# A change to a kernel

A Trainium2 kernel in raw Bass. Each change is traced through the code before it is run; then its result is given, and at the end why.

## The inputs

From the reference program:

~~~python
kernel_name = 'mk_perceiver_d1_seqx_r8_0be8db'
~~~

The reference program's inputs, by name, type and shape:

~~~text
x: float32 [1, 64, 512]
ctx_4096: float32 [1, 6272, 512]
L0_xattn_Wq: float32 [512, 4096]
L0_xattn_bq: float32 [4096]
L0_xattn_Wkv: float32 [512, 2048]
L0_xattn_bkv: float32 [2048]
L0_xattn_Wo: float32 [4096, 512]
L0_xattn_bo: float32 [512]
L0_attn_codes_attn: int32 [4, 512, 512]
L0_attn_scales_attn: float32 [4, 512, 8]
L0_attn_codes_gu: int32 [2, 1792, 512]
L0_attn_scales_gu: float32 [2, 1792, 8]
L0_attn_codes_down: int32 [512, 1792]
L0_attn_scales_down: float32 [512, 28]
L0_attn_lora_A_h: float32 [6, 16, 512]
L0_attn_lora_A_down: float32 [16, 1792]
L0_attn_lora_B_attn: float32 [4, 512, 16]
L0_attn_lora_B_gu: float32 [2, 1792, 16]
L0_attn_lora_B_down: float32 [512, 16]
L0_ffn_W_base: float32 [512, 512]
L0_ffn_b_base: float32 [512]
L0_ffn_enc0: float32 [32, 512]
L0_ffn_enc1: float32 [8, 512]
L0_ffn_coefs0: float32 [3, 512, 32]
L0_ffn_coefs1: float32 [3, 512, 8]
L0_ffn_mask0: bool [3, 512, 32]
L0_ffn_mask1: bool [3, 512, 8]
~~~

## The kernel

This version passes the check below. Parts that the changes do not touch are left out, as marked.

~~~python
from contextlib import ExitStack
import numpy as np
import concourse.bass as bass
from concourse import mybir
ALU = mybir.AluOpType
ACT = mybir.ActivationFunctionType
AX_X = mybir.AxisListType.X
F32 = mybir.dt.float32
F32R = mybir.dt.float32r
I32 = mybir.dt.int32
U16 = mybir.dt.uint16
U8 = mybir.dt.uint8
BF16 = mybir.dt.bfloat16
P = 128
HID = 512
KT = HID // P
TOK = 64
KEYS = 6272
D = 128
# ... lines 20 to 24 left out
CT = 7
CHUNK = CT * P
NCH = KEYS // CHUNK
HALF = CHUNK // 2
SCALE = float(1.0 / np.sqrt(D))
FFN = 1792
FT = FFN // P
RANK = 16
R0, R1, NEXP = 32, 8, 3
RR = R0 + R1
# ... lines 35 to 39 left out
TW = 512
# ... lines 41 to 45 left out
LINES = lines_above() + lines_below()
# ... lines 47 to 49 left out
NT = ATT_TILES + GU_TILES + FT
EXTRA = NT - NCH * NKV
PIECE = CHUNK // 4
# ... lines 53 to 63 left out
def perceiver_block(nc, x, ctx_t, wq, bq, wkv, bk, bv, wo, bo, codes, scales, lora_a, lora_a_down, lora_b,
                    lora_b_down, w_base, b_base, enc, coefs, mask, fourier, ident_in, out):
    with ExitStack() as top:
        def sem(name):
            return top.enter_context(nc.semaphore(name))
# ... lines 69 to 76 left out
        ident = sb(top, "ident", [P, P], F32)
# ... lines 78 to 93 left out
def whole(nc, ctx_t, x, wq, bq, wkv, bk, bv, codes, scales, weights, wo, bo, lora_a, lora_a_down, lora_b, lora_b_down,
          w_base, b_base, enc, coefs, mask, fourier, ident_in, out, ident, acc, denom, mins, bk_sb, bv_sb, wkv_hi,
          wkv_lo, q_hi, q_lo, even_hi, even_lo, where, sem, sb, psum):
    with ExitStack() as st:
        ctx_st = sb(st, "ctx_st", [P, PIECE], F32)
        ctx_hi = [even_hi, sb(st, "ctx_odd_hi", [P, KT, CHUNK], F32R)]
        ctx_lo = [even_lo, sb(st, "ctx_odd_lo", [P, KT, CHUNK], F32R)]
        v_hi = sb(st, "v_hi", [P, CT, 2 * D], F32R)
        v_lo = sb(st, "v_lo", [P, CT, 2 * D], F32R)
        k_hi = sb(st, "k_hi", [P, CHUNK], F32R)
# ... lines 104 to 112 left out
        scale = sb(st, "scale", [P, TW], F32)
# ... lines 114 to 117 left out
        p_s = psum(st, "p_s", [P, 2, 512])
# ... lines 119 to 133 left out
        NB = NCH * NKV
# ... lines 135 to 144 left out
        RING_ODD = 6
        WB = RING_ODD + 4 * (NKV // 2)
        WO_SLOTS = NH // 2
        SLOTS = (NH + NT - EXTRA) // 2 + KT // 2
        ITEMS = SLOTS + KT // 2
        GU_FIRST = ATT_TILES
        GU_PAIRS = GU_COLS // 2
        GU_STEPS = GU_PAIRS + 1
        LAST = GU_COLS - 1
        UPPER = slice(TOK, 2 * TOK)
        LOWER = slice(0, TOK)
        FOUR = range(WO_SLOTS + 3 * KT // 2, WO_SLOTS + 3 * KT // 2 + KT // 2)
        AHEAD = ((0, 3), (3, 6), (6, 9), (9, 12), (12, 14), (14, 16), (16, 18), (18, 22))
        SUMMED = range(WO_SLOTS, WO_SLOTS + 3 * KT // 2)
# ... lines 159 to 174 left out
        cm = over("cm", [P, KT, NEXP, RR], "ctx_odd_hi", RING_ODD * 2 * TW * 4 + 4 * TW)
        ws = over("ws", [P, KT, RR], "ctx_odd_hi", RING_ODD * 2 * TW * 4)
        mk = nc.alloc_sbuf_tensor_at("mk", [P, KT, NEXP, RR], U8, offset=where["ctx_st"] + 384)
        ring_odd = over("ring_odd", [P, RING_ODD, 2, TW], "ctx_odd_hi")
        extra = over("extra_tiles", [P, EXTRA, TW], "ctx_odd_hi", RING_ODD * 2 * TW * 4)
        ring_hi = over("ring_hi", [P, KT, 2 * NKV * D], "wkv_hi")
        ring_lo = over("ring_lo", [P, KT, 2 * NKV * D], "wkv_lo")
        def place_in_turn(place, tensors):
            got, skip = [], 0
            for name, shape in tensors:
# ... lines 185 to 208 stand in the diff
        w_in = [sem(f"w_in{i}") for i in range(WB)]
        w_used, small_in, late_in = sem("w_used"), sem("small_in"), sem("late_in")
        rows_in, gated_in = sem("rows_in"), sem("gated_in")
# ... lines 212 to 218 left out
        first_rounded, first_split = sem("first_rounded"), sem("first_split")
        wkv_in = [sem(f"wkv_in{w}") for w in range(NKV)]
        wkv_rounded, wkv_split, cleared = sem("wkv_rounded"), sem("wkv_split"), sem("cleared")
# ... lines 222 to 234 stand in the diff
            if m < RING_ODD:
                return ring_odd[:, m].rearrange("p t (b c) -> p (t b) c", b=2)
            pair, which = divmod(m - RING_ODD, 4)
            slab = ring_hi if which % 2 == 0 else ring_lo
            first = (which // 2 * NKV + 2 * pair) * D
            return slab[:, :, first:first + 2 * D]
        def tile_of(n, j):
            return tile_quarters(n)[:, 2 * j:2 * j + 2]
        def as_quarters(bank):
            return bank.rearrange("p (b c) -> p b c", b=2)
# ... lines 245 to 250 left out
        def tile_source(n, j):
            if n < WO_SLOTS:
                return wo[2 * n + j]
            if n in FOUR:
                return fourier[:, 2 * (n - FOUR[0]) + j]
            if n >= SLOTS:
                return w_base[:, 2 * (n - SLOTS) + j]
            return weights[tile_number(n, j)]
# ... lines 259 to 264 stand in the diff
        def step(name):
            if name not in names:
                names[name] = sem(name)
            return names[name]
        block = st.enter_context(nc.Block())
        @block.sync
        def _(sp):
            def load_ctx(s, piece, first=False):
                if not first:
                    sp.wait_ge(ctx_split, PIECES * (s - 1) + piece)
                k, q = piece // 4, piece % 4
                sp.dma_start(ctx_st[:], ctx_t[s, k, :, q * PIECE:(q + 1) * PIECE]).then_inc(ctx_in, 16)
            def codes_of(n, first=False):
                if not first:
                    sp.wait_ge(code_narrow, n)
                sp.dma_start(code[:], codes[n]).then_inc(code_in, 16)
            def scales_of(n, first=False):
                if not first:
                    sp.wait_ge(scaled, n)
                for b in range(2):
                    sp.dma_start(scale[b * QBLK:(b + 1) * QBLK, :],
                                 scales[n, b].partition_broadcast(QBLK)).then_inc(scale_in, 16)
            def load_slot(n):
                if n >= WB:
                    old = n - WB
                    if old in SUMMED:
                        sp.wait_ge(step("qkv_summed"), max(1, old - SUMMED[0] - KT + 1))
                    else:
                        sp.wait_ge(w_used, old + 1 if old < SUMMED[0] else old + 1 - len(SUMMED))
                if WO_SLOTS <= n < SLOTS and n not in FOUR:
                    sp.wait_ge(weight_out, 16 * (tile_number(n, 1) + 1))
                for j in range(2):
                    sp.dma_start(tile_of(n, j), as_quarters(tile_source(n, j))).then_inc(w_in[n % WB], 16)
            def tile_out(n):
                sp.wait_ge(scaled, n + 1)
                sp.dma_start(weights[n], slots[:, 3, :]).then_inc(weight_out, 16)
            def ring_slots(h):
                first, end = AHEAD[h]
                freed = (end - 1 - RING_ODD) // 4
                if freed < 0:
                    sp.wait_ge(kv_psum, k_use(NCH - 2, NKV - 2, 1) + 1)
                else:
                    sp.wait_ge(kv_psum, k_use(NCH - 1, 2 * freed, 1) + 1)
                for n in range(first, end):
                    load_slot(n)
            def load_wq(h):
                if h >= 2:
                    sp.wait_ge(q_psum, h - 1)
                sp.dma_start(wq_sb[h % 2][:], wq[:, :, h * TW:(h + 1) * TW]).then_inc(wq_in[h % 2], 16)
            def load_wkv(w):
                sp.dma_start(wkv_piece(wkv_raw, w), wkv_piece(wkv, w)).then_inc(wkv_in[w], 16)
            sp.dma_start(x_in_sb[:], x).then_inc(x_in, 16)
            sp.dma_start(ident[:], ident_in).then_inc(x_in, 16)
            load_wq(0)
            for k in range(KT):
                sp.dma_start(ctx_raw[:, k], ctx_t[0, k]).then_inc(first_in[k], 16)
                if k == 1:
                    for dst, src in ((bq_sb, bq), (bk_sb, bk), (bv_sb, bv)):
                        sp.dma_start(dst[:], src).then_inc(vecs_in, 16)
# ... lines 324 to 332 left out
            def chunk(s, last):
                piece = 0
                for pair in range(NKV // 2):
# ... lines 336 to 356 left out
                    if last and pair == 0:
                        for dst, src in ((co, coefs), (mk, mask)):
                            sp.dma_start(dst[:], src).then_inc(coef_in, 16)
# ... lines 360 to 366 left out
                    if end:
                        ring_slots(2 * pair + 1)
                        for dst, src in rows:
                            sp.dma_start(dst, src).then_inc(rows_in, 16)
                        for dst, src in smalls:
                            sp.dma_start(dst, src).then_inc(small_in, 16)
                        sp.wait_ge(scores_psum, 4 * NB)
                        for dst, src in gateds:
                            sp.dma_start(dst, src).then_inc(gated_in, 16)
# ... lines 376 to 387 left out
            sp.wait_ge(pt_psum, 4 * NB)
            for slot in range(WB + 6, SLOTS):
                load_slot(slot)
                if slot == WB + 12:
                    scales_of(NB + 1)
            for dst, src in late:
                sp.dma_start(dst, src).then_inc(late_in, 16)
# ... lines 395 to 402 stand in the diff
                n, k = PIECES * (s - 1) + piece, piece // 4
                keys = slice(piece % 4 * PIECE, (piece % 4 + 1) * PIECE)
                wait_apart(pool, ctx_rounded, n + 1, pool_passed)
                nc.gpsimd.tensor_tensor(ctx_lo[half][:, k, keys], ctx_st[:], ctx_hi[half][:, k, keys].bitcast(F32),
                                        ALU.subtract).then_inc(ctx_split, 1)
            def narrow(n, first=False):
                wait_apart(pool, code_in, 16 * (n + 1), pool_passed)
                if not first:
# ... lines 411 to 413 left out
            def line(j, slot):
                nc.gpsimd.tensor_scalar(slots[:, slot, :], code16[:], LINES[j][0], LINES[j][1], ALU.mult,
                                        ALU.add).then_inc(pool_lines, 1)
            def first_lines(n, first=False):
# ... lines 418 to 422 left out
                if not first:
                    wait_apart(pool, weight_out, 16 * min(n, NB), pool_passed)
# ... lines 425 to 428 left out
            def join(n):
                wait_apart(pool, merged, 6 * n + 6, pool_passed)
                nc.gpsimd.tensor_tensor(slots[:, 0, :], slots[:, 0, :], slots[:, 4, :], ALU.subtract).then_inc(joined, 1)
                wait_apart(pool, scale_in, 32 * (n + 1), pool_passed)
                wait_apart(pool, joined, n + 1, pool_passed)
                if n == NB:
                    wait_apart(pool, w_used, WO_SLOTS + len(FOUR), pool_passed)
                place = slots[:, 3, :] if n < NB else extra[:, n - NB, :]
                nc.gpsimd.tensor_tensor(place, slots[:, 0, :], scale[:], ALU.mult).then_inc(scaled, 1)
            def sum_coefs():
# ... lines 439 to 441 left out
                nc.gpsimd.tensor_tensor(cm[:], cm[:], co[:], ALU.mult).then_inc(masked, 1)
                wait_apart(pool, masked, 2, pool_passed)
                nc.gpsimd.tensor_tensor(ws[:], cm[:, :, 0, :], cm[:, :, 1, :], ALU.add).then_inc(masked, 1)
                wait_apart(pool, masked, 3, pool_passed)
                nc.gpsimd.tensor_tensor(ws[:], ws[:], cm[:, :, 2, :], ALU.add).then_inc(summed, 1)
            def add_rowsum(i, h):
                wait_apart(pool, alpha_ready, i + 1, pool_passed)
                nc.gpsimd.tensor_tensor(denom[:, h, :], denom[:, h, :], alpha[:, h % 4, :], ALU.mult).then_inc(
# ... lines 450 to 452 left out
                nc.gpsimd.tensor_tensor(denom[:, h, :], denom[:, h, :], rowsum[:, h % 4, :], ALU.add).then_inc(
# ... lines 454 to 461 left out
            nc.gpsimd.tensor_tensor(add_idents[:], ident[:, 0:TOK], ident[:, TOK:P], ALU.add).then_inc(idents_added, 1)
            narrow(0, True)
            first_lines(0, True)
            def chunk(s, par, last):
                piece = 0
                for pair in range(NKV // 2):
# ... lines 468 to 489 left out
                    if end:
                        wait_apart(pool, rows_in, 16 * len(rows), pool_passed)
                        nc.gpsimd.tensor_tensor(x_bo[:], x_sb[:], bo_sb[:], ALU.add).then_inc(step("x_bo"), 1)
                        nc.gpsimd.memset(la[:, :, 5 * RANK:6 * RANK], 0.0).then_inc(step("la_apart"), 1)
# ... lines 494 to 512 left out
        def _(pe):
# ... lines 514 to 556 left out
            def scores(i, h, kuse, static):
                if i < NKV:
                    pe.wait_ge(q_split, h + 1)
                for c in range(2):
                    pe.wait_ge(kv_split, kuse + c + 1)
                    for r in range(RT):
                        bank = p_s[:, r, 0:HALF] if c == 0 else p_kv[:, k_bank((h - 1) % NKV, r), 0:HALF]
# ... lines 564 to 585 left out
            def prev_values(s, h):
# ... lines 587 to 592 left out
                    pe.wait_ge(o_out, i)
                d = slice((hp % 2) * D, (hp % 2 + 1) * D)
                for t in range(CT):
                    m = split_matmuls(nc, p_o[:, 0:ROWS], v_hi[:, t, d], v_lo[:, t, d], pt_hi[:, t], pt_lo[:, t],
# ... lines 597 to 616 stand in the diff
                m.then_inc(step(name), 1)
            wo_psum, qkv_psum, down_psum = pb[WO_BANK], pb[QKV_BANK], pb[DOWN_BANK]
            def turn_attention(h):
                pe.wait_ge(divided, h + 1)
                if h >= 2:
                    pe.wait_ge(attn_t, h - 1)
                for r in range(RT):
# ... lines 624 to 636 stand in the diff
                    stream(wo_psum, [ot[:, h, (g + j) * TOK:(g + j + 1) * TOK] for j in range(2)], h + g == 0,
                           h == NKV - 1 and g == G - 2)
            def block_work(s, h, half, first, last):
                i = NKV * s + h
                first = first and h == 0
                last = last and h == NKV - 1
                kuse = 0 if first else k_use(s, h, 0) - 2 - (CT if h % 2 == 0 else 0)
                scores(i, h, kuse, first)
                if not first:
                    prev_values(s, h)
                if last:
                    pe.wait_ge(scores_out, 4 * NB)
# ... lines 649 to 724 left out
            turn_attention(6)
            turn_output(NB - 1)
            project_out(6)
# ... lines 728 to 769 stand in the diff
                pe.wait_ge(step("h_ready"), c + 1)
                if c >= 2:
                    pe.wait_ge(step("h_t"), c - 1)
                for j in range(2 if c < GU_PAIRS else 1):
                    m = nc.tensor.transpose(pb[c % 2][:, j * P:(j + 1) * P], gate[:, c % 2, 4, j * P:(j + 1) * P],
                                            ident[:])
                m.then_inc(step("h_turned"), 1)
            def gated_pair(c):
                bank = pb[GU_BANKS[c % 2]]
                if c == 0:
                    pe.wait_ge(gated_in, 16 * len(gateds))
# ... lines 781 to 787 stand in the diff
                        col = (2 * c + i) * 2 * P
                        m = nc.tensor.matmul(bank[HALVES[i], j * 2 * P:(j + 1) * 2 * P], e_small[:, 1 + j],
                                             lb_gu[:, j, col:col + 2 * P], start=False, stop=(j == 1))
                m.then_inc(step("gu_psum"), 1)
            def gated_last():
                bank = pb[GU_BANKS[GU_PAIRS % 2]]
# ... lines 794 to 802 stand in the diff
                                             tile[:, :, i * P:(i + 1) * P], start=(k == 0), stop=False)
                    if k % 2 == 1:
                        m.then_inc(w_used, 1)
                for j in range(2):
                    for i in range(2):
                        col = LAST * 2 * P + i * P
                        m = nc.tensor.matmul(bank[HALVES[i], j * P:(j + 1) * P], e_small[:, 1 + j],
                                             lb_gu[:, j, col:col + P], start=False, stop=(j == 1))
# ... lines 811 to 822 left out
            for n in range((FT - EXTRA) // 2):
                pe.wait_ge(step("h_t"), n // 2 + 1)
                stream(down_psum, [ht[:, 2 * n + j] for j in range(2)], n == 0)
                if n == 2:
                    turn_gated(GU_PAIRS)
            low_down(0, FT - EXTRA)
            pe.wait_ge(step("h_t"), GU_STEPS)
# ... lines 830 to 851 stand in the diff
                act.wait_ge(kv_psum, use + 1)
                nc.scalar.activation(dst, src, ACT.Identity, bias=0.0 if bias is None else bias).then_inc(kv_rounded, 1)
            def round_keys(use, bank, nh, c):
                round_kv(use, k_hi[:, c * HALF:(c + 1) * HALF], p_kv[:, bank, 0:HALF], bk_sb[:, nh:nh + 1])
            def round_values(s, h, t):
                round_kv(v_use(s, h, t), v_hi[:, t], p_kv[:, v_bank(h, t), 0:2 * D])
            def round_probs(i, c):
                act.wait_ge(pt_psum, 4 * i + c + 1)
                n = min(2, CT - 2 * c)
                nc.scalar.activation(pt_hi[:, 2 * c:2 * c + n, :].rearrange("p t q -> p (t q)"),
                                     p_t[:, c % 2, 0:n * ROWS], ACT.Copy).then_inc(pt_rounded, 1)
            def output_out(i):
                act.wait_ge(o_psum, i + 1)
                nc.scalar.activation(o_t[:], p_o[:, 0:ROWS], ACT.Copy).then_inc(o_out, 1)
            def round_ctx(s, h, par, q, last):
# ... lines 867 to 873 left out
                nc.scalar.activation(ctx_hi[1 - par][:, piece // 4, keys], ctx_st[:], ACT.Copy).then_inc(ctx_rounded, 1)
            def lines(n, first=False):
# ... lines 876 to 878 left out
                for k, (j, slot) in enumerate(ACT_LINES):
                    nc.scalar.activation(slots[:, slot, :], code16[:], ACT.Identity, bias=offsets[:, k:k + 1],
                                         scale=LINES[j][0]).then_inc(act_lines, 1)
            def load_table(function, place):
                nc.scalar.activation(spare[:, place:place + 1], ident[:, 0:1], function)
            def root(n):
                act.wait_ge(step("variance"), n + 1)
                nc.scalar.activation(mv[:, n, 3:4], mv[:, n, 2:3], ACT.Sqrt).then_inc(step("deviation"), 1)
# ... lines 887 to 892 left out
            def query_out(h):
# ... lines 894 to 896 left out
                nc.scalar.activation(q_part[:], p_o[:], ACT.Copy).then_inc(q_out, 1)
            def round_first(k):
                act.wait_ge(first_in[k], 16)
                nc.scalar.activation(even_hi[:, k], ctx_raw[:, k], ACT.Copy).then_inc(first_rounded, 1)
            def round_wkv(w):
                act.wait_ge(wkv_in[w], 16)
                nc.scalar.activation(wkv_piece(wkv_hi, w), wkv_piece(wkv_raw, w), ACT.Copy).then_inc(wkv_rounded, 1)
            def block_work(s, h, half, first, last):
# ... lines 905 to 911 left out
                for r in range(RT):
                    nc.scalar.activation(probs[:, r, :], probs[:, r, :], ACT.Exp, bias=mins[:, h, r, now:now + 1],
                                         scale=-1.0, accum_out=rowsum[:, par, r:r + 1]).then_inc(exp_ready, 1)
# ... lines 915 to 980 left out
            output_out(NB - 1)
            divide(NKV - 1)
            lines(NB)
# ... lines 984 to 990 stand in the diff
                w = 2 * P if c < GU_PAIRS else P
                act.wait_ge(step("gu_psum"), c + 1)
                if c >= 2:
                    act.wait_ge(step("one_plus"), c - 1)
                nc.scalar.activation(gate[:, c % 2, 0, 0:w], pb[GU_BANKS[c % 2]][:, 0:w], ACT.Exp,
# ... lines 996 to 1001 stand in the diff
                dve.wait_ge(kv_rounded, use + 1)
                if bias is None:
                    nc.vector.tensor_tensor(dst, src, hi.bitcast(F32), ALU.subtract).then_inc(kv_split, 1)
                else:
                    nc.vector.scalar_tensor_tensor(dst, src, bias, hi.bitcast(F32), ALU.add,
                                                   ALU.subtract).then_inc(kv_split, 1)
            def split_keys(use, bank, nh, c):
                keys = slice(c * HALF, (c + 1) * HALF)
                split_kv(use, k_lo[:, keys], p_kv[:, bank, 0:HALF], k_hi[:, keys], bk_sb[:, nh:nh + 1])
            def split_probs(i, c):
                dve.wait_ge(pt_rounded, 4 * i + c + 1)
                n = min(2, CT - 2 * c)
                nc.vector.tensor_tensor(pt_lo[:, 2 * c:2 * c + n, :].rearrange("p t q -> p (t q)"),
                                        p_t[:, c % 2, 0:n * ROWS],
                                        pt_hi[:, 2 * c:2 * c + n, :].rearrange("p t q -> p (t q)").bitcast(F32),
                                        ALU.subtract).then_inc(pt_split, 1)
# ... lines 1018 to 1025 left out
            def score_stats(i, h, half):
                now = 0 if half else 3
                for c in range(2):
                    for r in range(RT):
                        bank = p_s[:, r, 0:HALF] if c == 0 else p_kv[:, k_bank((h - 1) % NKV, r), 0:HALF]
                        dve.wait_ge(scores_psum, 4 * i + 2 * c + r + 1)
                        nc.vector.tensor_scalar(probs[:, r, c * HALF:(c + 1) * HALF], bank, -SCALE, None,
                                                ALU.mult, ALU.min,
                                                accum_out=mins[:, h, r, 1 + c:2 + c]).then_inc(scores_out, 1)
# ... lines 1035 to 1038 left out
                nc.vector.tensor_tensor(drop, mins[:, h, :, now], mins[:, h, :, 3 - now], ALU.subtract).then_inc(
                    max_ready, 1)
            def larger(slot, other):
                nc.vector.tensor_tensor(slots[:, slot, :], slots[:, slot, :], slots[:, other, :], ALU.max).then_inc(merged, 1)
# ... lines 1043 to 1045 left out
            def merge(n, k):
                if k == 0:
                    dve.wait_ge(pool_lines, 4 * n + 1)
                    dve.wait_ge(act_lines, 4 * n + 2)
                    larger_or_zero(0, 1)
                elif k == 1:
                    dve.wait_ge(pool_lines, 4 * n + 3)
                    larger(2, 3)
                elif k == 2:
                    dve.wait_ge(merged, 6 * n + 2)
                    larger(0, 2)
                elif k == 3:
                    dve.wait_ge(act_lines, 4 * n + 4)
                    larger_or_zero(4, 5)
                elif k == 4:
                    dve.wait_ge(pool_lines, 4 * n + 4)
                    larger(6, 1)
                else:
                    dve.wait_ge(merged, 6 * n + 5)
                    larger(4, 6)
# ... lines 1066 to 1068 left out
            def attention_t(h):
                dve.wait_ge(attn_turned, h + 1)
                nc.vector.tensor_scalar(ot[:, h, :], pb[h % 2][:, 0:ROWS], bv_sb[:, h:h + 1], None,
                                        ALU.add).then_inc(attn_t, 1)
# ... lines 1073 to 1075 left out
            def sum_q_k(n):
                q, k = WO_SLOTS + n, WO_SLOTS + pairs + n
                for p in (q, k):
                    dve.wait_ge(w_in[p % WB], 32 * (p // WB + 1))
                nc.vector.tensor_tensor(sum_quarters(n), tile_quarters(q), tile_quarters(k),
                                        ALU.add).then_inc(step("q_k_summed"), 1)
            def sum_v(n):
                p = WO_SLOTS + 2 * pairs + n
                dst = sum_quarters(n)
# ... lines 1085 to 1107 stand in the diff
                    step("copied"), 1)
            def finish_query(h):
                dve.wait_ge(q_turned, h + 1)
                if h >= 1:
                    dve.wait_ge(q_split, h)
                nc.vector.tensor_tensor(q_f[:].rearrange("p (g t) -> p g t", g=G),
                                        p_ot[:, ROWS:2 * ROWS].rearrange("p (g t) -> p g t", g=G),
                                        bq_sb[:, G * h:G * h + G].unsqueeze(2).broadcast_to([P, G, TOK]),
                                        ALU.add).then_inc(q_biased, 1)
# ... lines 1117 to 1119 left out
                nc.vector.tensor_tensor(q_lo[:, h], q_f[:], q_hi[:, h].bitcast(F32), ALU.subtract).then_inc(q_split, 1)
            def split_first(k):
                dve.wait_ge(first_rounded, k + 1)
                nc.vector.tensor_tensor(even_lo[:, k], ctx_raw[:, k], even_hi[:, k].bitcast(F32), ALU.subtract).then_inc(
                    first_split, 1)
            def split_wkv(w):
                dve.wait_ge(wkv_rounded, w + 1)
                nc.vector.tensor_tensor(wkv_piece(wkv_lo, w), wkv_piece(wkv_raw, w), wkv_piece(wkv_hi, w).bitcast(F32),
                                        ALU.subtract).then_inc(wkv_split, 1)
# ... lines 1129 to 1187 left out
            nc.vector.bn_stats(stats0[:], x_in_sb[:]).then_inc(ln_step, 1)
            dve.wait_ge(ln_step, 1)
            nc.vector.bn_aggr(mv0[:, 0:2], stats0[:]).then_inc(ln_step, 1)
            dve.wait_ge(ln_step, 2)
            nc.vector.tensor_scalar(mv0[:, 2:3], mv0[:, 1:2], EPS, None, ALU.add).then_inc(var_ready, 1)
# ... lines 1193 to 1195 left out
            nc.vector.tensor_scalar(xhat[:], x_in_sb[:], mv0[:, 0:1], mv0[:, 2:3], ALU.subtract,
                                    ALU.mult).then_inc(xhat_ready, 1)
# ... lines 1198 to 1223 left out
            add_output(NB - 1, NKV - 1)
            invert(NKV - 1)
            sum_v(0)
            attention_t(7)
# ... lines 1228 to 1258 stand in the diff
                dve.wait_ge(step("h_turned"), c + 1)
                bank = pb[c % 2]
                if c < GU_PAIRS:
                    for j in range(2):
                        m = nc.vector.tensor_copy(
                            ht[:, 4 * c:4 * c + 4, :].rearrange("p (i j) t -> p j i t", j=2)[:, j],
                            bank[:, j * P:(j + 1) * P].rearrange("p (i t) -> p i t", i=2))
                else:
                    m = nc.vector.tensor_copy(ht[:, 4 * c:4 * c + 2, :],
                                              bank[:, 0:P].rearrange("p (i t) -> p i t", i=2))
                m.then_inc(step("h_t"), 1)
            for c in range(GU_STEPS):
                bank = pb[GU_BANKS[c % 2]]
                w = 2 * P if c < GU_PAIRS else P
                dve.wait_ge(step("exp_gate"), c + 1)
                nc.vector.tensor_scalar(gate[:, c % 2, 1, 0:w], gate[:, c % 2, 0, 0:w], 1.0, None, ALU.add).then_inc(
# ... lines 1275 to 1278 left out
                nc.vector.tensor_tensor(gate[:, c % 2, 3, 0:w], gate[:, c % 2, 2, 0:w], bank[:, 0:w],
                                        ALU.mult).then_inc(step("silu"), 1)
# ... lines 1281 to 1283 left out
                nc.vector.tensor_tensor(gate[:, c % 2, 4, 0:w], gate[:, c % 2, 3, 0:w], bank[:, w:2 * w],
                                        ALU.mult).then_inc(step("h_ready"), 1)
                if c == 0:
                    merge(NB + 1, 4)
                    merge(NB + 1, 5)
                else:
                    gated_t(c - 1)
            gated_t(GU_STEPS - 1)
# ... lines 1292 to 1312 stand in the diff
    rows[0] = 1.0 / np.sqrt(n)
    for f in range(1, (n - 1) // 2 + 1):
        rows[2 * f - 1] = np.sqrt(2.0 / n) * np.cos(2 * np.pi * f * t / n)
        rows[2 * f] = np.sqrt(2.0 / n) * np.sin(2 * np.pi * f * t / n)
    rows[n - 1] = (1.0 - 2.0 * (t % 2)) / np.sqrt(n)
    return rows.astype(np.float32)
def kernel(**inputs):
# ... lines 1320 to 1333 left out
        both = gate_up.reshape(2, GU_COLS, TW // 2, -1).transpose(1, 0, 2, 3).reshape(GU_COLS, TW, -1)
        return _np.concatenate([f(m) for m in att] + [f(m) for m in both] + [f(down)])
    lb_gu = a["L0_attn_lora_B_gu"]
# ... lines 1337 to 1377 left out
~~~

## The check

Each version is built for the chip and then run in the instruction-level simulator with its race detector on. The run must end, and the outputs must be finite and agree with the reference within bounds. A version can fail by a data race, a semaphore race, a deadlock, NaN or inf, wrong values, a read of memory that it has not written, or a refusal by the build. The simulator fills memory that was never written with NaN and refuses most reads of bytes that still belong to an earlier tile. The race detector takes semaphore waits and drains, with what follows from them, as order. Queue order serves between TensorE's matmuls and transposes, except in the row-tile case below; on another engine it does not order a compute instruction's write after an earlier compute instruction's read, whatever the distance. It also counts as data races, when nothing orders them, two engines on one PSUM bank and 32-partition quadrant, reads included; two matmuls from different row tiles of one tiling mode into one bank and quadrant; and two Pool instructions in which different Q7 cores both read or both write the same 16 partitions, the cores being counted from each operand's start partition. A wait on an engine's compute instruction covers its earlier compute instructions. Most reads of SBUF or PSUM bytes last written under another tensor's name are refused, padding included.

## Change 1, to the kernel above

~~~diff
--- before.py
+++ after.py
@@ -185,24 +185,26 @@
                 got.append(over(name, shape, place, skip))
                 skip += -(-4 * int(np.prod(shape[1:])) // 32) * 32
             return got
-        row = [TOK, HID]
+        row = [P, TW // 2]
         turned_rows = [P, KT, TOK]
         ot, qkv_sum, x_sb, bo_sb, x_bo, la, lb_qkv, lb_o = place_in_turn("ctx_even_hi", (
             ("ot", [P, NKV, ROWS]), ("qkv_sum", [P, KT, TW]), ("x_sb", row), ("bo_sb", row), ("x_bo", row),
             ("la", [P, KT, 7 * RANK]), ("lb_qkv", [3 * RANK, HID]), ("lb_o", [RANK, HID])))
         lb_gu, lad, en, e_f, e_qkv = place_in_turn("q_hi", (
-            ("lb_gu", [RANK, 2, FFN]), ("lad", [P, FT, RANK]), ("en", [P, KT, RR]), ("e_f", [RR, TOK]),
+            ("lb_gu", [RANK, 2, FFN]), ("lad", [P, FT, RANK]), ("en", [P, KT, RR]), ("e_f", [P, TOK]),
             ("e_qkv", [3 * RANK, TOK])))
-        xa, z, halves, zt = place_in_turn("k_hi", (("xa", row), ("z", row), ("halves", [P, HID]), ("zt", turned_rows)))
-        y, y_xa, xb, z2, sums, res, at, yt = place_in_turn("v_hi", (
-            ("y", row), ("y_xa", row), ("xb", row), ("z2", row), ("sums", row), ("res", row),
+        xa, av, zt, means = place_in_turn("k_hi", (
+            ("xa", row), ("av", row), ("zt", turned_rows), ("means", [P, TOK])))
+        y, y_xa, xb, sums, res, at, yt = place_in_turn("v_hi", (
+            ("y", row), ("y_xa", row), ("xb", row), ("sums", row), ("res", row),
             ("at", turned_rows), ("yt", turned_rows)))
         gate, ht = place_in_turn("pt_hi", (("gate", [P, 2, 5, 2 * P]), ("ht", [P, FT, TOK])))
         bb_sb, lb_d, w_four, z2t = place_in_turn("probs", (
-            ("bb_sb", row), ("lb_d", [RANK, HID]), ("w_four", [RR, HID]), ("z2t", turned_rows)))
+            ("bb_sb", row), ("lb_d", [RANK, HID]), ("w_four", row), ("z2t", turned_rows)))
         e_small, = place_in_turn("o_t", (("e_small", [RANK, 4, TOK]),))
-        stats, mv, spare, two_idents = place_in_turn("ctx_st", (
-            ("stats", [TOK, 2, 6]), ("mv", [TOK, 2, 4]), ("spare", [P, 8]), ("two_idents", [P, TOK])))
+        stats, mv, spare, row_sums, two_idents = place_in_turn("ctx_st", (
+            ("stats", [P, 2, 2, 6]), ("mv", [P, 2, 4]), ("spare", [P, 8]), ("row_sums", [P, 2]),
+            ("two_idents", [P, TOK])))
         pb = [p_kv[:, 0], p_kv[:, 1], p_s[:, 0], p_s[:, 1], p_t[:, 0], p_t[:, 1], p_o[:], p_ot[:]]
         WO_BANK, TURN_BANK, RANK_BANK, QKV_BANK, DOWN_BANK = 2, 3, 4, 5, 7
         GU_BANKS = (5, 6)
@@ -222,13 +224,17 @@
         masked, summed = sem("masked"), sem("summed")
         denom_summed, inverted, divided = sem("denom_summed"), sem("inverted"), sem("divided")
         attn_turned, attn_t = sem("attn_turned"), sem("attn_t")
-        rows = [(bo_sb[:], bo.partition_broadcast(TOK)), (x_sb[:], x)]
+        HALF_COLS = [slice(i * TW // 2, (i + 1) * TW // 2) for i in range(2)]
+        HALVES = (LOWER, UPPER)
+        rows = [(bo_sb[HALVES[i], :], bo[HALF_COLS[i]].partition_broadcast(TOK)) for i in range(2)]
+        rows += [(x_sb[HALVES[i], :], x[:, HALF_COLS[i]]) for i in range(2)]
         smalls = [(la[:, :, 0:5 * RANK], lora_a[:, :, 0:5 * RANK]),
                   (la[:, :, 6 * RANK:7 * RANK], lora_a[:, :, 5 * RANK:6 * RANK]), (lb_qkv[:], lora_b[0:3 * RANK, 0:HID]),
                   (lb_o[:], lora_b[3 * RANK:4 * RANK, 0:HID])]
         gateds = [(lb_gu[:, 0, :], lora_b[4 * RANK:5 * RANK, :]), (lb_gu[:, 1, :], lora_b[5 * RANK:6 * RANK, :]),
                   (lad[:], lora_a_down), (en[:], enc)]
-        late = [(lb_d[:], lora_b_down), (bb_sb[:], b_base.partition_broadcast(TOK))]
+        late = [(lb_d[:], lora_b_down)]
+        late += [(bb_sb[HALVES[i], :], b_base[HALF_COLS[i]].partition_broadcast(TOK)) for i in range(2)]
         names = {}
         def tile_quarters(n):
             m = n % WB
@@ -259,6 +265,8 @@
         def wkv_piece(slab, w):
             first = (w % 2 * NKV + w // 2 * 2) * D
             return slab[:, :, first:first + 2 * D]
+        def place_of(k):
+            return 2 * (k % 2) + k // 2
         def q_halves(bank):
             return (bank[0:TOK, :], bank[TOK:2 * TOK, :])
         TURNS = ("z", "a", "y", "z2")
@@ -395,8 +403,8 @@
             for slot in range(SLOTS, ITEMS):
                 load_slot(slot)
             sp.wait_ge(step("final"), 1)
-            sp.dma_start(out, res[:]).then_inc(step("stored"), 16)
-            sp.wait_ge(step("stored"), 16)
+            sp.dma_start(out[:, HALF_COLS[0]], res[LOWER, :]).then_inc(step("stored"), 16)
+            sp.wait_ge(step("stored"), 32)
         @block.gpsimd
         def _(pool):
             def split_ctx(s, piece, half):
@@ -597,20 +605,38 @@
                                       start=(t == 0), stop=(t == CT - 1))
                 m.then_inc(o_psum, 1)
             used = [0]
-            HALVES = (LOWER, UPPER)
-            def stream(bank, lhs, first, last=False, upper_done=False, upper_first=False):
+            def next_slot():
                 n = used[0]
                 used[0] += 1
                 pe.wait_ge(w_in[n % WB], 32 * (n // WB + 1))
+                return n
+            def stream(bank, lhs, first, last=False):
+                n = next_slot()
                 for j in range(2):
-                    m = nc.tensor.matmul(as_quarters(bank[HALVES[j], :]), lhs[j], tile_of(n, j), start=(first or (upper_first and j == 1)),
-                                         stop=(last or (upper_done and j == 1)))
+                    for i in range(2):
+                        m = nc.tensor.matmul(bank[HALVES[i], 0:TW // 2], lhs[j], tile_of(n, j)[:, i],
+                                             start=(first and j == 0), stop=(last and j == 1))
                 m.then_inc(w_used, 1)
-            def turn(name, src, dst):
-                for k in range(KT):
-                    m = nc.tensor.transpose(dst[:, k * TOK:(k + 1) * TOK], src[:, k * P:(k + 1) * P],
-                                            ident[0:TOK, 0:TOK])
+            def stream_apart(bank, lhs, first):
+                n = next_slot()
+                for j in range(2):
+                    m = nc.tensor.matmul(as_quarters(bank[HALVES[j], :]), lhs, tile_of(n, j), start=first, stop=False)
+                m.then_inc(w_used, 1)
+            def turn(src, dst):
+                for k in range(2):
+                    m = nc.tensor.transpose(dst[:, k * P:(k + 1) * P], src[:, k * P:(k + 1) * P], ident[:])
                 m.then_inc(step("turned"), 1)
+            def mean_and_turn(n, src):
+                pe.wait_ge(step("rows"), n + 1)
+                nc.tensor.matmul(pb[TURN_BANK][:, 2 * P:2 * P + TOK], row_sums[:, n:n + 1].broadcast_to([P, P]),
+                                 two_idents[:], start=True, stop=True).then_inc(step("mean_psum"), 1)
+                turn(src, pb[TURN_BANK])
+            def swap_moments(n):
+                pe.wait_ge(step("moments"), n + 1)
+                for i in range(2):
+                    m = nc.tensor.matmul(pb[TURN_BANK][HALVES[i], 3 * P:3 * P + 6], ident[:, HALVES[1 - i]],
+                                         stats[:, n, 0], start=True, stop=True)
+                m.then_inc(step("swapped"), 1)
             def into_rank(dst, lhs, rhs, name):
                 for k in range(len(lhs)):
                     m = nc.tensor.matmul(dst, lhs[k], rhs[k], start=(k == 0), stop=(k == len(lhs) - 1))
@@ -624,13 +650,9 @@
                     m = nc.tensor.transpose(pb[h % 2][:, r * P:(r + 1) * P], acc[:, h, r, :], ident[:])
                 m.then_inc(attn_turned, 1)
             def add_low_rank(bank, lhs, rhs):
-                nc.tensor.matmul(bank[LOWER, 0:TW // 2], lhs, rhs[:, 0:TW // 2], start=False, stop=True)
-                return nc.tensor.matmul(bank[UPPER, TW // 2:TW], lhs, rhs[:, TW // 2:TW], start=False, stop=True)
-            def turn_and_add(name, src, dst):
-                for k in range(KT):
-                    m = nc.tensor.matmul(dst[:, k * TOK:(k + 1) * TOK], src[:, k * P:(k + 1) * P], two_idents[:],
-                                         start=True, stop=True)
-                m.then_inc(step("turned"), 1)
+                for i in range(2):
+                    m = nc.tensor.matmul(bank[HALVES[i], 0:TW // 2], lhs, rhs[:, HALF_COLS[i]], start=False, stop=True)
+                return m
             def project_out(h):
                 pe.wait_ge(attn_t, h + 1)
                 for g in range(0, G, 2):
@@ -728,42 +750,47 @@
             turn_attention(7)
             project_out(7)
             used[0] += 3 * KT // 2
+            def fold(n):
+                slot = next_slot()
+                for j in range(2):
+                    k = 2 * n + j
+                    for i in range(2):
+                        m = nc.tensor.matmul(pb[DOWN_BANK][i * TOK:i * TOK + RR, 0:TW // 2], ws[:, k, :],
+                                             tile_of(slot, j)[:, i], start=(k == 0), stop=(k == KT - 1))
+                m.then_inc(w_used, 1)
             pe.wait_ge(summed, 1)
-            for n in FOUR:
-                used[0] += 1
-                pe.wait_ge(w_in[n % WB], 32 * (n // WB + 1))
-                for j in range(2):
-                    k = 2 * (n - FOUR[0]) + j
-                    m = nc.tensor.matmul(as_quarters(pb[DOWN_BANK][0:RR, :]), ws[:, k, :], tile_of(n, j), start=(k == 0),
-                                         stop=(k == KT - 1))
-                m.then_inc(w_used, 1)
-            pe.wait_ge(step("normed"), 1)
-            turn("z", z, pb[TURN_BANK])
+            fold(0)
+            pe.wait_ge(step("two_idents"), 1)
+            mean_and_turn(0, xa)
+            fold(1)
+            zts = [zt[:, place_of(k)] for k in range(KT)]
             pe.wait_ge(small_in, 16 * len(smalls))
             pe.wait_ge(step("copied"), TURNS.index("z") + 1)
-            into_rank(pb[RANK_BANK][0:3 * RANK, 0:TOK], [la[:, k, 0:3 * RANK] for k in range(KT)],
-                      [zt[:, k] for k in range(KT)], "low_qkv")
+            into_rank(pb[RANK_BANK][0:3 * RANK, 0:TOK], [la[:, k, 0:3 * RANK] for k in range(KT)], zts, "low_qkv")
+            swap_moments(0)
             for k in range(KT):
                 pe.wait_ge(step("qkv_summed"), k // 2 + 1)
-                m = nc.tensor.matmul(qkv_psum[HALVES[k % 2], :], zt[:, k], qkv_sum[:, k], start=(k < 2),
-                                     stop=False)
+                for i in range(2):
+                    m = nc.tensor.matmul(qkv_psum[HALVES[i], 0:TW // 2], zts[k], qkv_sum[:, k, HALF_COLS[i]],
+                                         start=(k == 0), stop=False)
             pe.wait_ge(step("e_qkv"), 1)
             add_low_rank(qkv_psum, e_qkv[:], lb_qkv[:]).then_inc(step("qkv_psum"), 1)
+            for k in range(KT):
+                i = k // 2
+                nc.tensor.matmul(wo_psum[HALVES[i], k % 2 * P:(k % 2 + 1) * P], zts[k], ident[:], start=True, stop=False)
             pe.wait_ge(step("av"), 1)
-            pe.wait_ge(step("two_idents"), 1)
-            turn_and_add("a", halves, pb[TURN_BANK])
-            nc.tensor.matmul(wo_psum[LOWER, :], ident[0:TOK, 0:TOK], z[:], start=True, stop=False)
+            turn(av, pb[TURN_BANK])
+            ats = [at[:, place_of(k)] for k in range(KT)]
             pe.wait_ge(step("copied"), TURNS.index("a") + 1)
-            into_rank(pb[RANK_BANK][0:RANK, 0:TOK], [la[:, k, 3 * RANK:4 * RANK] for k in range(KT)],
-                      [at[:, k] for k in range(KT)], "low_o")
+            into_rank(pb[RANK_BANK][0:RANK, 0:TOK], [la[:, k, 3 * RANK:4 * RANK] for k in range(KT)], ats, "low_o")
             for n in range(KT // 2):
-                stream(wo_psum, [at[:, 2 * n + j] for j in range(2)], False, upper_first=(n == 0))
+                stream(wo_psum, ats[2 * n:2 * n + 2], False)
             pe.wait_ge(step("e_o"), 1)
             add_low_rank(wo_psum, e_small[:, 0], lb_o[:]).then_inc(step("o_psum_t"), 1)
             pe.wait_ge(step("y"), 1)
-            turn_and_add("y", halves, pb[TURN_BANK])
+            turn(y, pb[TURN_BANK])
             pe.wait_ge(step("copied"), TURNS.index("y") + 1)
-            yts = [yt[:, k] for k in range(KT)]
+            yts = [yt[:, place_of(k)] for k in range(KT)]
             pe.wait_ge(step("la_apart"), 1)
             into_rank(pb[RANK_BANK][0:3 * RANK, 0:TOK], [la[:, k, 4 * RANK:7 * RANK] for k in range(KT)], yts, "low_gu")
             def turn_gated(c):
@@ -781,7 +808,7 @@
                 if c >= 2:
                     pe.wait_ge(step("h_ready"), c - 1)
                 for k in range(KT):
-                    stream(bank, [yts[k], yts[k]], k == 0)
+                    stream_apart(bank, yts[k], k == 0)
                 pe.wait_ge(step("e_gu"), 1)
                 for j in range(2):
                     for i in range(2):
@@ -794,9 +821,7 @@
                 pe.wait_ge(step("h_ready"), GU_PAIRS - 1)
                 for k in range(KT):
                     if k % 2 == 0:
-                        n = used[0]
-                        used[0] += 1
-                        pe.wait_ge(w_in[n % WB], 32 * (n // WB + 1))
+                        n = next_slot()
                     tile = tile_of(n, k % 2)
                     for i in range(2):
                         m = nc.tensor.matmul(bank[HALVES[i], 0:2 * P].rearrange("p (j c) -> p j c", j=2), yts[k],
@@ -830,22 +855,30 @@
             low_down(FT - EXTRA, FT).then_inc(step("low_d"), 1)
             pe.wait_ge(scaled, NT)
             for e in range(EXTRA):
-                m = nc.tensor.matmul(down_psum[HALVES[e], :], ht[:, FT - EXTRA + e],
-                                     extra[:, e, :], start=False, stop=(e == 1))
-            m.then_inc(step("d_upper"), 1)
+                for i in range(2):
+                    nc.tensor.matmul(down_psum[HALVES[i], 0:TW // 2], ht[:, FT - EXTRA + e],
+                                     extra[:, e, HALF_COLS[i]], start=False, stop=False)
             pe.wait_ge(late_in, 16 * len(late))
             pe.wait_ge(step("e_d"), 1)
-            nc.tensor.matmul(down_psum[LOWER, :], e_small[:, 3], lb_d[:], start=False, stop=True).then_inc(step("d_psum"), 1)
-            pe.wait_ge(step("normed"), 2)
-            turn("z2", z2, pb[TURN_BANK])
+            add_low_rank(down_psum, e_small[:, 3], lb_d[:]).then_inc(step("d_psum"), 1)
+            mean_and_turn(1, xb)
+            z2ts = [z2t[:, place_of(k)] for k in range(KT)]
             pe.wait_ge(step("copied"), TURNS.index("z2") + 1)
-            into_rank(pb[RANK_BANK][0:RR, 0:TOK], [en[:, k] for k in range(KT)], [z2t[:, k] for k in range(KT)],
-                      "low_f")
+            for k in range(KT):
+                for i in range(2):
+                    m = nc.tensor.matmul(pb[RANK_BANK][i * TOK:i * TOK + RR, 0:TOK], en[:, k], z2ts[k], start=(k == 0),
+                                         stop=(k == KT - 1))
+            m.then_inc(step("low_f"), 1)
+            swap_moments(1)
             for n in range(KT // 2):
-                stream(wo_psum, [z2t[:, 2 * n + j] for j in range(2)], n == 0, upper_done=(n == KT // 2 - 1))
+                stream(wo_psum, z2ts[2 * n:2 * n + 2], n == 0)
             pe.wait_ge(step("e_f"), 1)
             pe.wait_ge(step("folded_out"), 1)
-            nc.tensor.matmul(wo_psum[LOWER, :], e_f[:], w_four[:], start=False, stop=True).then_inc(step("f_psum"), 1)
+            for i in range(2):
+                rank_rows = slice(i * TOK, i * TOK + RR)
+                m = nc.tensor.matmul(wo_psum[HALVES[i], 0:TW // 2], e_f[rank_rows, :], w_four[rank_rows, :], start=False,
+                                     stop=True)
+            m.then_inc(step("f_psum"), 1)
         @block.scalar
         def _(act):
             def round_kv(use, dst, src, bias=None):
@@ -984,7 +1017,7 @@
             load_table(ACT.Sqrt, 0)
             root(0)
             act.wait_ge(w_used, WO_SLOTS + len(FOUR))
-            nc.scalar.activation(w_four[:], pb[DOWN_BANK][0:RR, :], ACT.Copy, scale=0.5).then_inc(step("folded_out"), 1)
+            nc.scalar.activation(w_four[:], pb[DOWN_BANK][:, 0:TW // 2], ACT.Copy, scale=0.5).then_inc(step("folded_out"), 1)
             lines(NB + 1)
             load_table(ACT.Exp, 1)
             for c in range(GU_STEPS):
@@ -996,6 +1029,8 @@
                                      scale=-1.0).then_inc(step("exp_gate"), 1)
             load_table(ACT.Sqrt, 2)
             root(1)
+            act.wait_ge(step("final"), 1)
+            act.dma_start(out[:, HALF_COLS[1]], res[UPPER, :]).then_inc(step("stored"), 16)
         @block.vector
         def _(dve):
             def split_kv(use, dst, src, hi, bias=None):
@@ -1085,23 +1120,30 @@
                 dve.wait_ge(step("q_k_summed"), n + 1)
                 dve.wait_ge(w_in[p % WB], 32 * (p // WB + 1))
                 nc.vector.tensor_tensor(dst, dst, tile_quarters(p), ALU.add).then_inc(step("qkv_summed"), 1)
-            def add_halves(dst, bank, other, name):
-                nc.vector.tensor_tensor(dst[:], bank[UPPER, :], other[:], ALU.add).then_inc(step(name), 1)
-                dve.wait_ge(step(name), 1)
-            def norm(n, rows, dst, meanwhile=None):
+            def sum_rows(n, dst, bank, other):
+                nc.vector.scalar_tensor_tensor(dst[:], bank[:, 0:TW // 2], 1.0, other[:], ALU.mult, ALU.add,
+                                               accum_out=row_sums[:, n:n + 1]).then_inc(step("rows"), 1)
+            def center(n, rows, dst, name):
                 dve.wait_ge(step("rows"), n + 1)
-                nc.vector.bn_stats(stats[:, n], rows).then_inc(step("moments"), 1)
-                dve.wait_ge(step("moments"), n + 1)
-                nc.vector.bn_aggr(mv[:, n, 0:2], stats[:, n]).then_inc(step("mean"), 1)
+                nc.vector.bn_stats(stats[:, n, 0], rows[:]).then_inc(step("moments"), 1)
+                dve.wait_ge(step("mean_psum"), n + 1)
+                nc.vector.tensor_scalar(means[:], pb[TURN_BANK][:, 2 * P:2 * P + TOK], 1.0 / HID, None,
+                                        ALU.mult).then_inc(step("mean"), 1)
                 dve.wait_ge(step("mean"), n + 1)
+                dve.wait_ge(step("turned"), TURNS.index(name) + 1)
+                nc.vector.tensor_tensor(dst[:], pb[TURN_BANK][:, 0:KT * TOK].rearrange("p (k t) -> p k t", k=KT),
+                                        means[:].unsqueeze(1).broadcast_to([P, KT, TOK]),
+                                        ALU.subtract).then_inc(step("copied"), 1)
+            def spread(n):
+                dve.wait_ge(step("swapped"), n + 1)
+                nc.vector.tensor_copy(stats[:, n, 1], pb[TURN_BANK][:, 3 * P:3 * P + 6]).then_inc(step("both_moments"), 1)
+                dve.wait_ge(step("both_moments"), n + 1)
+                nc.vector.bn_aggr(mv[:, n, 0:2], stats[:, n]).then_inc(step("aggregate"), 1)
+                dve.wait_ge(step("aggregate"), n + 1)
                 nc.vector.tensor_scalar(mv[:, n, 2:3], mv[:, n, 1:2], EPS, None, ALU.add).then_inc(step("variance"), 1)
-                if meanwhile:
-                    meanwhile()
+            def inverse(n):
                 dve.wait_ge(step("deviation"), n + 1)
                 nc.vector.reciprocal(mv[:, n, 2:3], mv[:, n, 3:4]).then_inc(step("inverse"), 1)
-                dve.wait_ge(step("inverse"), n + 1)
-                nc.vector.tensor_scalar(dst, rows, mv[:, n, 0:1], mv[:, n, 2:3], ALU.subtract,
-                                        ALU.mult).then_inc(step("normed"), 1)
             def turned(name, dst, bank):
                 dve.wait_ge(step("turned"), TURNS.index(name) + 1)
                 nc.vector.tensor_copy(dst[:], bank[:, 0:KT * TOK].rearrange("p (k t) -> p k t", k=KT)).then_inc(
@@ -1228,31 +1270,33 @@
             sum_v(1)
             dve.wait_ge(step("x_bo"), 1)
             dve.wait_ge(w_used, WO_SLOTS)
-            add_halves(xa, pb[WO_BANK], x_bo, "wo_upper_added")
-            nc.vector.tensor_tensor(xa[:], pb[WO_BANK][LOWER, :], xa[:], ALU.add).then_inc(step("rows"), 1)
-            norm(0, xa[:], z[:])
-            turned("z", zt, pb[TURN_BANK])
-            merge(NB, 0)
+            sum_rows(0, xa, pb[WO_BANK], x_bo)
+            center(0, xa, zt, "z")
             dve.wait_ge(step("low_qkv"), 1)
             nc.vector.tensor_copy(e_qkv[:], pb[RANK_BANK][0:3 * RANK, 0:TOK]).then_inc(step("e_qkv"), 1)
-            for k in range(1, 5):
-                merge(NB, k)
+            spread(0)
+            merge(NB, 0)
+            merge(NB, 1)
+            inverse(0)
             dve.wait_ge(step("qkv_psum"), 1)
-            nc.vector.tensor_scalar(halves[:], pb[QKV_BANK], 1.0 / 3.0, None, ALU.mult).then_inc(step("av"), 1)
+            nc.vector.tensor_scalar(av[:], pb[QKV_BANK][:, 0:TW // 2], 1.0 / 3.0, None, ALU.mult).then_inc(step("av"), 1)
             turned("a", at, pb[TURN_BANK])
-            merge(NB, 5)
+            merge(NB, 2)
             dve.wait_ge(step("low_o"), 1)
             nc.vector.tensor_copy(e_small[:, 0], pb[RANK_BANK][0:RANK, 0:TOK]).then_inc(step("e_o"), 1)
+            merge(NB, 3)
+            merge(NB, 4)
+            dve.wait_ge(step("inverse"), 1)
             dve.wait_ge(step("o_psum_t"), 1)
-            nc.vector.tensor_copy(halves[:], pb[WO_BANK]).then_inc(step("y"), 1)
+            nc.vector.tensor_scalar(y[:], pb[WO_BANK][:, 0:TW // 2], mv[:, 0, 2:3], None, ALU.mult).then_inc(step("y"), 1)
             turned("y", yt, pb[TURN_BANK])
+            merge(NB, 5)
             dve.wait_ge(step("low_gu"), 1)
             for j in range(2):
                 m = nc.vector.tensor_copy(e_small[:, 1 + j], pb[RANK_BANK][2 * j * RANK:(2 * j + 1) * RANK, 0:TOK])
             m.then_inc(step("e_gu"), 1)
-            nc.vector.tensor_tensor(y_xa[:], pb[WO_BANK][UPPER, :], xa[:], ALU.add).then_inc(step("upper_plus_xa"), 1)
-            dve.wait_ge(step("upper_plus_xa"), 1)
-            nc.vector.tensor_tensor(y_xa[:], pb[WO_BANK][LOWER, :], y_xa[:], ALU.add).then_inc(step("y_plus_xa"), 1)
+            dve.wait_ge(step("y"), 1)
+            nc.vector.tensor_tensor(y_xa[:], y[:], xa[:], ALU.add).then_inc(step("y_plus_xa"), 1)
             for k in range(4):
                 merge(NB + 1, k)
             def gated_t(c):
@@ -1292,21 +1336,20 @@
             dve.wait_ge(step("low_d"), 1)
             nc.vector.tensor_copy(e_small[:, 3], pb[RANK_BANK][0:RANK, 0:TOK]).then_inc(step("e_d"), 1)
             dve.wait_ge(step("y_plus_xa"), 1)
-            dve.wait_ge(step("d_upper"), 1)
-            add_halves(xb, pb[DOWN_BANK], y_xa, "xb_upper")
             dve.wait_ge(step("d_psum"), 1)
-            nc.vector.tensor_tensor(xb[:], pb[DOWN_BANK][LOWER, :], xb[:], ALU.add).then_inc(step("rows"), 1)
-            norm(1, xb[:], z2[:])
+            sum_rows(1, xb, pb[DOWN_BANK], y_xa)
+            center(1, xb, z2t, "z2")
+            dve.wait_ge(step("low_f"), 1)
+            nc.vector.tensor_copy(e_f[:], pb[RANK_BANK][:, 0:TOK]).then_inc(step("e_f"), 1)
+            spread(1)
             dve.wait_ge(late_in, 16 * len(late))
             nc.vector.tensor_tensor(sums[:], xb[:], bb_sb[:], ALU.add).then_inc(step("with_bb"), 1)
-            turned("z2", z2t, pb[TURN_BANK])
-            dve.wait_ge(step("low_f"), 1)
-            nc.vector.tensor_copy(e_f[:], pb[RANK_BANK][0:RR, 0:TOK]).then_inc(step("e_f"), 1)
+            inverse(1)
+            dve.wait_ge(step("inverse"), 2)
             dve.wait_ge(step("with_bb"), 1)
-            dve.wait_ge(w_used, ITEMS - len(SUMMED))
-            add_halves(res, pb[WO_BANK], sums, "res_upper")
             dve.wait_ge(step("f_psum"), 1)
-            nc.vector.tensor_tensor(res[:], pb[WO_BANK][LOWER, :], res[:], ALU.add).then_inc(step("final"), 1)
+            nc.vector.scalar_tensor_tensor(res[:], pb[WO_BANK][:, 0:TW // 2], mv[:, 1, 2:3], sums[:], ALU.mult,
+                                           ALU.add).then_inc(step("final"), 1)
 def fourier_matrix(n):
     t = np.arange(n)
     rows = np.zeros((n, n))
~~~

### Trace

1. Inventory, in diff order.
- Rows become [P, 256]: half i of the features sits on partitions 64i to 64i+63. `halves`, `z`, `z2` go; `av`, `means`, `row_sums` come; `e_f` and `w_four` widen; `stats` becomes [P, 2, 2, 6].
- DMA lists for `bo`, `x`, `b_base` are split into halves. `place_of` is new.
- The store is split between SP and ACT, and `stored` is awaited at 32.
- TensorE: `stream` writes both halves in columns 0:256. `stream_apart`, `mean_and_turn`, `swap_moments`, `fold` are new, and so is a loop putting centred rows into `wo_psum`.
- ACT: `w_four` reads 128 partitions of DOWN_BANK.
- VectorE: `sum_rows`, `center`, `spread`, `inverse` replace `add_halves` and `norm`.

2. Placement in `ctx_st`. The old sizes are 64+32+32+256 = 384 bytes, exactly where `mk` begins. The new sizes are stats 96, mv 32, spare 32, row_sums 32, two_idents 256, so `two_idents` spans 192 to 448. `mk` holds 4·3·40 = 480 bytes, 384 to 864. Bytes 384 to 447 are now shared. The writer of `two_idents` and the first instruction of `sum_coefs` are left out. If the writer follows the `masked` waits in Pool's `sum_coefs`, the sharing is harmless; if not, it is a race or a refused read. This stays open.

3. `stream`. `tile_of(n, j)` is [P, 2, 256], so `[:, i]` is [P, 256], and lhs [P, 64] gives output [64, 256]. With `first`, j=0 starts on partitions 0:64 and then on 64:128. These are different quadrants, so neither clears the other's bits. j=1 accumulates. `next_slot` keeps the w_in wait, and `w_used` still rises once per slot.

4. Turned layout. `turn` transposes two [128, 128] blocks. Column block 2k'+half holds feature tile 2·half+k'. For tile k the block is 2(k%2)+k//2, which `place_of` gives.

5. Mean. `row_sums` broadcast to [P, P] against `two_idents` sums partitions t and t+64 on all 128 outputs. Scaled by 1/512, that is the token mean. `center` waits on `mean_psum`, `mean` and `turned`. The broadcast stationary operand repeats one element along the free dimension, and dim 0 still steps one row.

6. Variance. `swap_moments` uses `ident[:, HALVES[1 - i]]`, so each half receives the other's six statistics at columns 384:390. Its two starts fall in different quadrants. `spread` waits on `swapped` before copying, then on `both_moments` and `aggregate`. PE's next write to TURN_BANK, `turn(av, ...)`, waits on `av`, which VectorE issues after that copy, so the wait covers the read.

7. `fold`. Outputs land on partitions 0:40 and 64:104. ACT reads all 128 partitions, columns 0:256. Is the rest written? DOWN_BANK is `p_ot`, and its earlier output turns are in omitted lines. Only 0:40 and 64:104 are later consumed, through `rank_rows`. The wait `w_used >= WO_SLOTS + len(FOUR)` covers fold(1). `e_f` copies RANK_BANK in the same manner: `round_probs` reads `p_t[:, c % 2, 0:n * ROWS]` whole, so that bank was filled.

8. Final low-rank matmuls. Operands `e_f[rank_rows]` and `w_four[rank_rows]` start at 0 and 64, on legal row positions, with outputs on the matching halves, hence disjoint quadrants. The preceding streams occupy all rows of the array, overlapping each of these row tiles.

9. The new residual loop writes `wo_psum[HALVES[i], k % 2 * P:(k % 2 + 1) * P]` with `i = k // 2` and `start=True` for each k.
- k=0: partitions 0:64, columns 0:128. Bits of the bank in quadrants 0 and 1 are cleared, then columns 0:128 are set.
- k=1: the same partitions, columns 128:256, again `start=True`.
- k=2 and k=3: the same on partitions 64:128.
Does k=1 disturb k=0? The Trainium skill's PSUM page states that a first_mm matmul clears has_written bits over the whole 2 KiB bank in the quadrants written, whichever columns it writes, and leaves the data. So after k=1 the bits of columns 0:128 are clear in quadrants 0 and 1, and after k=3 likewise in quadrants 2 and 3.

10. Next writer of that bank: `stream(wo_psum, ats[2 * n:2 * n + 2], False)`. Its first matmul has start False and covers columns 0:256. Columns 128:256 have set bits and accumulate. Columns 0:128 have clear bits and are overwritten. The centred `xa` for features 0:128 and 256:384 vanishes. Could the old bits survive from `project_out`? No: k=1 clears the bank's bits for those quadrants. The passing kernel used one 512-column `start=True` matmul for `z`, so it had no such second start.

11. Consequence. `y` is read from WO_BANK times `mv[:, 0, 2:3]`. Half the features lack the normalised residual, an order-one term. It feeds `yt`, the gated projection, `y_xa`, `xb` and the output. Values stay finite and no unordered access is involved. The next group there starts with n == 0 whole-width, so it is sound by itself.

12. Remaining places. `inverse(0)` waits on ACT's `root(0)`, which waits on `variance` from `spread(0)`, issued earlier: no cycle. `av` is read after its semaphore. `e_qkv` is copied before `low_o` reuses RANK_BANK, ordered through `av`. Both stores wait on `final`, read disjoint partitions of `res` and write disjoint output columns. Neither store alone can meet 32.

13. Weighing. By the PSUM page, the lost accumulation in steps 9 and 10 occurs on every schedule. The overlap in step 2 depends on unprinted lines, and could fail earlier as a race or a refused read, but the printed lines do not establish it. The forecast is a completed run with finite, wrong values.

Verdict before the run: it gives wrong values (chance of passing: 6 in 100).

### Result

The version failed with a data race.

~~~text
PsumBankConflict: PSUM bank conflict (core 0): DVE READ(p_s) and the earlier PE WRITE(p_s) both use PSUM bank 3, partitions 0-31, and nothing orders them: the earlier instruction is PE instruction #6595 and engine DVE is only synchronized with PE instructions through #6593.
Prior Instruction I-11133 :  PE Matmult out=[dt.float32@p_s_set+640:[[1024, 128], [1, 128]]] in=[dt.float32@ident_set:[[128, 128], [1, 128]], dt.float32@xa_83_set+128:[[256, 128], [1, 128]]] start_tensor_calc=True stop_tensor_calc=True is_transpose=True tile_size=(128, 128) tile_position=(0, 0)  update:S[turned]++1
Current Instruction I-16248 : DVE TensorScalarPtr wait:S[mean_psum]>=1 out=[dt.float32@means_86_set:[[64, 128], [1, 64]]] in=[dt.float32@p_s_set+768:[[1024, 128], [1, 64]], 0.001953125] op0=AluOpType.mult reverse0=False op1=AluOpType.bypass reverse1=False apply_transpose=False is_tensor_scalar_addr=False is_scalar_tensor_tensor=False is_tensor_tensor_scan=False negate_second_output=False  update:S[mean]++1
Prior Instruction Traceback:
  File 
~~~

## Trying a fix

The prior instruction is PE #6595, the second transpose of `turn(xa)`: p_s+640, `turned`, bank 3. The current one is DVE's write of `means` from p_s+768 in that bank, waiting only on `mean_psum`, hence ordered through #6593, the mean matmul. `mean_and_turn` raises `mean_psum` before both transposes; `center`, added by the change, awaits `turned` only after that read. Disjoint columns do not help: bank and quadrant collide. The read can wait on `turned`, which needs nothing from `means`, so moving that wait keeps the design and serves both calls. The traceback is cut. Steps 9 and 10 also hold: repeated starts drop half the centred rows. Starting `wo_psum` with the first full-width `stream`, then adding the rows, cures that without any second start.

~~~diff
--- before.py
+++ after.py
@@ -776,7 +776,4 @@
             pe.wait_ge(step("e_qkv"), 1)
             add_low_rank(qkv_psum, e_qkv[:], lb_qkv[:]).then_inc(step("qkv_psum"), 1)
-            for k in range(KT):
-                i = k // 2
-                nc.tensor.matmul(wo_psum[HALVES[i], k % 2 * P:(k % 2 + 1) * P], zts[k], ident[:], start=True, stop=False)
             pe.wait_ge(step("av"), 1)
             turn(av, pb[TURN_BANK])
@@ -785,5 +782,8 @@
             into_rank(pb[RANK_BANK][0:RANK, 0:TOK], [la[:, k, 3 * RANK:4 * RANK] for k in range(KT)], ats, "low_o")
             for n in range(KT // 2):
-                stream(wo_psum, ats[2 * n:2 * n + 2], False)
+                stream(wo_psum, ats[2 * n:2 * n + 2], n == 0)
+            for k in range(KT):
+                i = k // 2
+                nc.tensor.matmul(wo_psum[HALVES[i], k % 2 * P:(k % 2 + 1) * P], zts[k], ident[:], start=False, stop=False)
             pe.wait_ge(step("e_o"), 1)
             add_low_rank(wo_psum, e_small[:, 0], lb_o[:]).then_inc(step("o_psum_t"), 1)
@@ -1128,8 +1128,8 @@
                 nc.vector.bn_stats(stats[:, n, 0], rows[:]).then_inc(step("moments"), 1)
                 dve.wait_ge(step("mean_psum"), n + 1)
+                dve.wait_ge(step("turned"), TURNS.index(name) + 1)
                 nc.vector.tensor_scalar(means[:], pb[TURN_BANK][:, 2 * P:2 * P + TOK], 1.0 / HID, None,
                                         ALU.mult).then_inc(step("mean"), 1)
                 dve.wait_ge(step("mean"), n + 1)
-                dve.wait_ge(step("turned"), TURNS.index(name) + 1)
                 nc.vector.tensor_tensor(dst[:], pb[TURN_BANK][:, 0:KT * TOK].rearrange("p (k t) -> p k t", k=KT),
                                         means[:].unsqueeze(1).broadcast_to([P, KT, TOK]),
~~~

Both reads of TURN_BANK in `center` now follow the last transpose, and PE awaits `copied` before `swap_moments` writes there again. In `wo_psum` the first stream starts all 256 columns of each half, so the four later matmuls accumulate; `w_used` counts and slot order stay. No cycle arises, since PE reaches `turned` without `means`. What remains is a fault in the later, not yet executed code, or in values resting on left-out lines; passing is likelier than not. Chance of passing: 77 in 100.

The patched version passed the check.

The pass confirms the one hunk in `center` and the two on `wo_psum` together (not run on a chip); none was tested alone, so the value loss of steps 9 and 10 was not shown by a run. Moving the wait cures the conflict. Given up are two overlaps: scaling the mean beside the transposes, and adding the centred rows before the wait for `av`. The printed lines show no further place to mend.

## Why change 1 failed

The deciding rule is in the check and in the Trainium skill's PSUM page: two engines must be kept apart by bank and quadrant, not by address. Before the change, the wait for `turned` stood ahead of VectorE's read of this bank.

For the second fault, the rule is that a start clears the written-bits of the whole bank in the quadrants it writes, and a later matmul without a start overwrites where a bit is clear.

On a chip the first fault would be exposed too: the page reports `PSUM_COLLISION` and mostly wrong read data for a TensorE write overlapping a VectorE read. This kernel was not run on one.

The trace in hindsight. Step 5 went wrong. It listed that "`center` waits on `mean_psum`, `mean` and `turned`" as one set, without placing each wait against the first PSUM read. Listing which PE writes to bank 3 come after the `mean_psum` increment would have shown the conflict. Step 11's "no unordered access is involved" is true of the lost accumulation alone, not of the whole version. The ranking in step 13 and its forecast of a completed run inherit the error of step 5.

Steps 9 and 10 found a second fault, sound by the PSUM page. The race stopped the run first.

Step 2's arithmetic (448 against 384) is correct. The patched version leaves that layout as it is and passes, so the shared bytes did no harm there.

To carry over. When a PSUM result is signalled in the middle of a run of TensorE writes to one bank, check that each write issued after the signal into a quadrant of that bank that the reader reads, even at other columns, is either covered by the reader's wait or itself waits for the read. Take each wait at its place relative to the read, not as part of a list.
